# A change to a kernel

A Trainium2 kernel in Tile. Each change is traced through the code before it is run; then its result is given, and at the end why.

## The inputs

From the reference program:

~~~python
kernel_name = 'mk_cond_resid_d1_seqx_r2_c37050'
_drawn_inputs = setup_inputs
def setup_inputs(seed: int=0):
    np.random.seed(seed)
    _w = jnp.asarray
    def _rec_inputs():
        import jax
        import jax.numpy as jnp
        _rk = jax.random.key(seed)
        x = 7.22e-05 + 1 * jax.random.normal(jax.random.fold_in(_rk, 1), (8, 512, 1024), jnp.float32)
        _lenS = 512 - jax.random.randint(jax.random.fold_in(_rk, 7), (8,), 0, max(1, 512 // 4) + 1, jnp.int32)
        _lenS2 = 512 - jax.random.randint(jax.random.fold_in(_rk, 8), (8,), 0, max(1, 512 // 4) + 1, jnp.int32)
        cond_2048 = jax.random.bernoulli(jax.random.fold_in(_rk, 11), 0.5063, (8, 1024)).astype(jnp.float32)
        return (x, cond_2048)
    x, cond_2048 = _rec_inputs()
    def _L0_cond_setup():
        import jax, jax.numpy as jnp
        import numpy as np
        NH = 8
        NEG = -1e+30
        key = jax.random.key(seed)
        k1, k2, k3, k4 = jax.random.split(key, 4)
        B, D, T = (4, 512, 1024)
        x = jax.random.normal(k1, (B, D, T), dtype=jnp.float32)
        mask = jax.random.randint(k2, (B, T), 0, 2).astype(jnp.float32)
        lim = float(np.sqrt(6.0 / (D + D)))
        Wq = jax.random.uniform(k3, (D, D), dtype=jnp.float32, minval=-lim, maxval=lim)
        Wo = jax.random.uniform(k4, (D, D), dtype=jnp.float32, minval=-lim, maxval=lim)
        return {'x': x, 'mask': mask, 'Wq': Wq, 'Wo': Wo}
    _L0_cond_all = _L0_cond_setup()
    _L0_cond_in = {k: v for k, v in _L0_cond_all.items() if k in ('Wq', 'Wo')}
    del _L0_cond_all
    return {'x': x, 'cond_2048': cond_2048, 'L0_cond_Wq': _L0_cond_in['Wq'], 'L0_cond_Wo': _L0_cond_in['Wo']}
def setup_inputs(seed=0):
    import zlib
    import numpy as np
    out = dict(_drawn_inputs(seed))
    spreads = {}
    factors = {}
    for name, (base, spread) in spreads.items():
        noise = np.random.default_rng([zlib.crc32(name.encode()), seed]).standard_normal(out[name].shape)
        drawn = base * np.exp(spread * noise) if base else spread * noise
        out[name] = jnp.asarray(drawn.astype(out[name].dtype))
    for name, factor in factors.items():
        out[name] = (out[name] * factor).astype(out[name].dtype)
    return out
~~~

## The kernel

This version passes the check below.

~~~python
import math
from collections import deque
from contextlib import ExitStack
import concourse.bass as bass
import concourse.tile as tile
from concourse import mybir
from concourse.masks import make_identity
from concourse._compat import with_exitstack
F32 = mybir.dt.float32
AF = mybir.ActivationFunctionType
ALU = mybir.AluOpType
AX = mybir.AxisListType
PSUM = bass.MemoryType.PSUM
NH = 8
NEG = -1e30
@with_exitstack
def kernel_body(
    ctx: ExitStack,
    tc: tile.TileContext,
    x: bass.AP,
    mask: bass.AP,
    wq: bass.AP,
    wo: bass.AP,
    out: bass.AP,
):
    nc = tc.nc
    B, D, T = x.shape
    P = 128
    DK = D // NH
    SCALE = 1.0 / math.sqrt(DK)
    ND = D // P
    NT = T // P
    NB = 512
    NN = T // NB
    R = DK
    const = ctx.enter_context(tc.tile_pool(name="const", bufs=1))
    xp = ctx.enter_context(tc.tile_pool(name="xp", bufs=3))
    p2 = ctx.enter_context(tc.tile_pool(name="p2", bufs=2))
    p3 = ctx.enter_context(tc.tile_pool(name="p3", bufs=3))
    ps_s = ctx.enter_context(tc.tile_pool(name="ps_s", bufs=2, space=PSUM))
    ps_t = ctx.enter_context(tc.tile_pool(name="ps_t", bufs=3, space=PSUM))
    ps_v = ctx.enter_context(tc.tile_pool(name="ps_v", bufs=1, space=PSUM))
    ident = const.tile([P, P], F32, name="ident")
    make_identity(nc, ident)
    wqT = const.tile([P, ND, D], F32, name="wqT")
    woT = const.tile([P, ND, D], F32, name="woT")
    xs, masks, pens = {}, {}, {}
    def load_batch(b):
        xt = xp.tile([P, ND, T], F32, tag="x", name=f"x_{b}")
        for c in range(ND):
            nc.sync.dma_start(xt[:, c, :], x[b, c * P : (c + 1) * P, :])
        cb = p2.tile([P, T], F32, tag="cb", name=f"cb_{b}")
        nc.sync.dma_start(cb, mask[b].partition_broadcast(P))
        pen = p2.tile([P, T], F32, tag="pen", name=f"pen_{b}")
        nc.gpsimd.tensor_scalar(
            pen[R : R + 1, :], cb[R : R + 1, :], 1.0, -NEG, ALU.subtract, ALU.mult
        )
        xs[b], masks[b], pens[b] = xt, cb, pen
    def load_weights(w, wT, nm):
        wn = p2.tile([P, ND, D], F32, tag="wn", name=f"{nm}_n", bufs=1)
        nc.sync.dma_start(wn, w.rearrange("(c p) d -> p c d", p=P))
        for dc in range(ND):
            pt = ps_t.tile([P, NB], F32, tag="t", name=f"{nm}_t{dc}")
            for ec in range(ND):
                nc.tensor.transpose(
                    pt[:, ec * P : (ec + 1) * P], wn[:, ec, dc * P : (dc + 1) * P], ident
                )
            nc.any.tensor_copy(wT[:, dc, :], pt)
    pairs = {}
    def prep_tasks(b, pr):
        qT = p2.tile([P, T], F32, tag="qT", name=f"qT_{b}_{pr}")
        ka = p2.tile([R + 1, 2, T], F32, tag="ka", name=f"ka_{b}_{pr}")
        qa = p2.tile([R + 1, 2, T], F32, tag="qa", name=f"qa_{b}_{pr}")
        v = p2.tile([P, NT, P], F32, tag="v", name=f"v_{b}_{pr}")
        pairs[b, pr] = (ka, qa, v)
        cb, pen = masks[b], pens[b]
        def rows():
            for j in range(2):
                nc.gpsimd.tensor_copy(ka[R : R + 1, j, :], pen[R : R + 1, :])
                nc.gpsimd.tensor_copy(qa[R : R + 1, j, :], cb[R : R + 1, :])
        def project(n):
            cols = slice(n * NB, (n + 1) * NB)
            pq = ps_t.tile([P, NB], F32, tag="t", name=f"pq_{b}_{pr}_{n}")
            for dc in range(ND):
                nc.tensor.matmul(
                    pq,
                    wqT[:, dc, pr * P : (pr + 1) * P],
                    xs[b][:, dc, cols],
                    start=(dc == 0),
                    stop=(dc == ND - 1),
                )
            nc.scalar.copy(qT[:, cols], pq)
            for j in range(2):
                h = slice(j * DK, (j + 1) * DK)
                nc.vector.tensor_tensor(ka[0:DK, j, cols], qT[h, cols], cb[h, cols], ALU.mult)
            nc.gpsimd.tensor_scalar(qa[0:DK, :, cols], ka[0:DK, :, cols], SCALE, None, ALU.mult)
        def values(g):
            pv = ps_t.tile([P, NB], F32, tag="t", name=f"pv_{b}_{pr}_{g}")
            for i in range(NB // P):
                t = g * (NB // P) + i
                nc.tensor.transpose(pv[:, i * P : (i + 1) * P], qT[:, t * P : (t + 1) * P], ident)
            nc.vector.tensor_copy(
                v[:, g * (NB // P) : (g + 1) * (NB // P), :].rearrange("p a b -> p (a b)"), pv
            )
        tasks = [rows] + [lambda n=n: project(n) for n in range(NN)]
        return tasks + [lambda g=g: values(g) for g in range(NN)]
    def scores(u):
        b, pr, j, qc = u
        ka, qa, _ = pairs[b, pr]
        s = ps_s.tile([P, T], F32, tag="s", name="s_%d_%d_%d_%d" % u)
        for n in range(NN):
            nc.tensor.matmul(
                s[:, n * NB : (n + 1) * NB],
                qa[:, j, qc * P : (qc + 1) * P],
                ka[:, j, n * NB : (n + 1) * NB],
                start=True,
                stop=True,
            )
        nmax = p3.tile([P, 1], F32, tag="nmax", name="nmax_%d_%d_%d_%d" % u)
        nc.vector.tensor_reduce(nmax, s, AX.X, ALU.max, negate=True)
        if qc == 0:
            sums[b, pr, j] = p2.tile([P, NT], F32, tag="sum", name=f"sum_{b}_{pr}_{j}")
        e = p3.tile([P, T], F32, tag="e", name="e_%d_%d_%d_%d" % u)
        nc.scalar.activation(
            e, s, AF.Exp, bias=nmax, accum_out=sums[b, pr, j][:, qc : qc + 1]
        )
        es[u] = e
    def turn(u):
        e = es.pop(u)
        eT = p3.tile([P, NT, P], F32, tag="eT", name="eT_%d_%d_%d_%d" % u)
        for g in range(NN):
            pt = ps_t.tile([P, NB], F32, tag="t", name="pt_%d_%d_%d_%d_" % u + str(g))
            for i in range(NB // P):
                k = g * (NB // P) + i
                nc.tensor.transpose(pt[:, i * P : (i + 1) * P], e[:, k * P : (k + 1) * P], ident)
            dst = eT[:, g * (NB // P) : (g + 1) * (NB // P), :].rearrange("p a b -> p (a b)")
            if g == 0:
                nc.vector.tensor_copy(dst, pt)
            else:
                nc.scalar.copy(dst, pt)
        eTs[u] = eT
    def attend(u):
        b, pr, j, qc = u
        eT = eTs.pop(u)
        v = pairs[b, pr][2]
        if qc == 0:
            avs[b, pr, j] = ps_v.tile([P, NT, DK], F32, tag="av", name=f"av_{b}_{pr}_{j}")
        av = avs[b, pr, j]
        for k in range(NT):
            nc.tensor.matmul(
                av[:, qc, :],
                eT[:, k, :],
                v[:, k, j * DK : (j + 1) * DK],
                start=(k == 0),
                stop=(k == NT - 1),
            )
        if qc < NT - 1:
            return
        del avs[b, pr, j]
        rinv = p2.tile([P, NT], F32, tag="rinv", name=f"rinv_{b}_{pr}_{j}")
        nc.vector.reciprocal(rinv, sums.pop((b, pr, j)))
        if j == 0:
            cxs[b, pr] = p2.tile([P, NT, P], F32, tag="cx", name=f"cx_{b}_{pr}")
        cx = cxs[b, pr]
        nc.vector.tensor_tensor(
            cx[:, :, j * DK : (j + 1) * DK],
            av,
            rinv.unsqueeze(2).to_broadcast([P, NT, DK]),
            ALU.mult,
        )
        if j == 0:
            return
        del cxs[b, pr], pairs[b, pr]
        if pr == 0:
            cTs[b] = p2.tile([P, ND, T], F32, tag="cT", name=f"cT_{b}")
        extra.extend(lambda g=g: turn_context(b, pr, cx, g) for g in range(NN))
        if pr == ND - 1:
            extra.extend(lambda ec=ec, n=n: output(b, ec, n) for ec in range(ND) for n in range(NN))
    def turn_context(b, pr, cx, g):
        pc = ps_t.tile([P, NB], F32, tag="t", name=f"pc_{b}_{pr}_{g}")
        for i in range(NB // P):
            nc.tensor.transpose(pc[:, i * P : (i + 1) * P], cx[:, g * (NB // P) + i, :], ident)
        nc.vector.tensor_copy(cTs[b][:, pr, g * NB : (g + 1) * NB], pc)
    def output(b, ec, n):
        cols = slice(n * NB, (n + 1) * NB)
        po = ps_t.tile([P, NB], F32, tag="t", name=f"po_{b}_{ec}_{n}")
        for dc in range(ND):
            nc.tensor.matmul(
                po,
                woT[:, dc, ec * P : (ec + 1) * P],
                cTs[b][:, dc, cols],
                start=(dc == 0),
                stop=(dc == ND - 1),
            )
        o = p3.tile([P, NB], F32, tag="o", name=f"o_{b}_{ec}_{n}")
        nc.vector.tensor_tensor(o, po, xs[b][:, ec, cols], ALU.add)
        nc.gpsimd.dma_start(out[b, ec * P : (ec + 1) * P, cols], o)
    sums, es, eTs, avs, cxs, cTs = {}, {}, {}, {}, {}, {}
    extra = deque()
    order = [(b, pr) for b in range(B) for pr in range(ND)]
    load_weights(wq, wqT, "wq")
    load_batch(0)
    for task in prep_tasks(*order[0]):
        task()
    load_weights(wo, woT, "wo")
    units = [(b, pr, j, qc) for b, pr in order for j in range(2) for qc in range(NT)]
    for i in range(len(units) + 2):
        if i < len(units):
            b, pr, j, qc = units[i]
            if j == 0 and qc == 0:
                if pr == 0 and b + 1 < B:
                    load_batch(b + 1)
                nxt = order.index((b, pr)) + 1
                if nxt < len(order):
                    extra.extend(prep_tasks(*order[nxt]))
            scores(units[i])
        if 1 <= i <= len(units):
            turn(units[i - 1])
        if i >= 2:
            attend(units[i - 2])
        if extra:
            extra.popleft()()
    while extra:
        extra.popleft()()
_INS = ['x', 'cond_2048', 'L0_cond_Wq', 'L0_cond_Wo']
_OUTS = [((8, 512, 1024), 'float32')]
def kernel(**inputs):
    import numpy as _np
    import concourse.bacc as _bacc
    import concourse.tile as _tile
    from concourse import mybir as _mybir
    from concourse.bass_utils import run_bass_kernel_spmd as _run
    nc = _bacc.Bacc("TRN2", target_bir_lowering=False, num_devices=1)
    arrays, args = {}, []
    for name in _INS:
        a = _np.ascontiguousarray(inputs[name])
        arrays[f"in_{name}_dram"] = a
        args.append(nc.dram_tensor(f"in_{name}_dram", a.shape, _mybir.dt.from_np(a.dtype), kind="ExternalInput").ap())
    for i, (shape, dtype) in enumerate(_OUTS):
        dt = _mybir.dt.from_np(_np.dtype(dtype))
        args.append(nc.dram_tensor(f"out_{i}_dram", shape, dt, kind="ExternalOutput").ap())
    with _tile.TileContext(nc) as tc:
        kernel_body(tc, *args)
    r = _run(nc, [arrays], core_ids=[0])
    got = tuple(r.results[0][f"out_{i}_dram"] for i in range(len(_OUTS)))
    return got[0]
~~~

## The check

Each version is built for the chip and then run in the instruction-level simulator with its race detector on. The run must end, and the outputs must be finite and agree with the reference within bounds. A version can fail by a data race, a semaphore race, a deadlock, NaN or inf, wrong values, a read of memory that it has not written, or a refusal by the build. The simulator fills memory that was never written with NaN and refuses most reads of bytes that still belong to an earlier tile. Tile gives a tile its slot at its first write; tiles of one tag take their slots in the order in which the code first writes them, while other ready work may be reordered; a deadlock over slots is found when the kernel is built.

## Change 1, to the kernel above

~~~diff
--- before.py
+++ after.py
@@ -9,10 +9,11 @@
 F32 = mybir.dt.float32
 AF = mybir.ActivationFunctionType
 ALU = mybir.AluOpType
-AX = mybir.AxisListType
 PSUM = bass.MemoryType.PSUM
+DRAM = bass.MemoryType.DRAM
 NH = 8
 NEG = -1e30
+BIG = 3.0e38
 @with_exitstack
 def kernel_body(
     ctx: ExitStack,
@@ -32,196 +33,238 @@
     NT = T // P
     NB = 512
     NN = T // NB
-    R = DK
+    G = NB // P
     const = ctx.enter_context(tc.tile_pool(name="const", bufs=1))
-    xp = ctx.enter_context(tc.tile_pool(name="xp", bufs=3))
-    p2 = ctx.enter_context(tc.tile_pool(name="p2", bufs=2))
-    p3 = ctx.enter_context(tc.tile_pool(name="p3", bufs=3))
-    ps_s = ctx.enter_context(tc.tile_pool(name="ps_s", bufs=2, space=PSUM))
-    ps_t = ctx.enter_context(tc.tile_pool(name="ps_t", bufs=3, space=PSUM))
-    ps_v = ctx.enter_context(tc.tile_pool(name="ps_v", bufs=1, space=PSUM))
+    sb = ctx.enter_context(tc.tile_pool(name="sb", bufs=2))
+    ps = ctx.enter_context(tc.tile_pool(name="ps", bufs=2, space=PSUM))
+    dr = ctx.enter_context(tc.tile_pool(name="dr", bufs=2, space=DRAM))
     ident = const.tile([P, P], F32, name="ident")
     make_identity(nc, ident)
     wqT = const.tile([P, ND, D], F32, name="wqT")
     woT = const.tile([P, ND, D], F32, name="woT")
-    xs, masks, pens = {}, {}, {}
+    def bank(name):
+        return ps.tile([P, NB], F32, tag="t", name=name, bufs=3)
+    turns = [0]
+    def evict(dst, src):
+        turns[0] += 1
+        if turns[0] % 2:
+            nc.scalar.copy(dst, src)
+        else:
+            nc.vector.tensor_copy(dst, src)
+    xs, cqs, ncs, npens = {}, {}, {}, {}
     def load_batch(b):
-        xt = xp.tile([P, ND, T], F32, tag="x", name=f"x_{b}")
+        xs[b] = []
         for c in range(ND):
-            nc.sync.dma_start(xt[:, c, :], x[b, c * P : (c + 1) * P, :])
-        cb = p2.tile([P, T], F32, tag="cb", name=f"cb_{b}")
-        nc.sync.dma_start(cb, mask[b].partition_broadcast(P))
-        pen = p2.tile([P, T], F32, tag="pen", name=f"pen_{b}")
-        nc.gpsimd.tensor_scalar(
-            pen[R : R + 1, :], cb[R : R + 1, :], 1.0, -NEG, ALU.subtract, ALU.mult
-        )
-        xs[b], masks[b], pens[b] = xt, cb, pen
+            xt = sb.tile([P, T], F32, tag="x", name=f"x_{b}_{c}", bufs=2 * ND)
+            nc.sync.dma_start(xt, x[b, c * P : (c + 1) * P, :])
+            xs[b].append(xt)
+        cq = sb.tile([P, NT], F32, tag="cq", name=f"cq_{b}")
+        with nc.allow_non_contiguous_dma(reason="a column of the mask"):
+            nc.sync.dma_start(cq, mask[b].rearrange("(t p) -> p t", p=P))
+        n = sb.tile([P, T], F32, tag="nc", name=f"nc_{b}")
+        nc.sync.dma_start(n, mask[b].partition_broadcast(P))
+        npen = sb.tile([P, T], F32, tag="npen", name=f"npen_{b}")
+        nc.gpsimd.tensor_scalar(npen, n, -1.0, NEG, ALU.add, ALU.mult)
+        nc.gpsimd.tensor_scalar(n, n, -SCALE, None, ALU.mult)
+        cqs[b], ncs[b], npens[b] = cq, n, npen
     def load_weights(w, wT, nm):
-        wn = p2.tile([P, ND, D], F32, tag="wn", name=f"{nm}_n", bufs=1)
+        wn = sb.tile([P, ND, D], F32, tag="eT", name=f"{nm}_n")
         nc.sync.dma_start(wn, w.rearrange("(c p) d -> p c d", p=P))
         for dc in range(ND):
-            pt = ps_t.tile([P, NB], F32, tag="t", name=f"{nm}_t{dc}")
+            pt = bank(f"{nm}_t{dc}")
             for ec in range(ND):
                 nc.tensor.transpose(
                     pt[:, ec * P : (ec + 1) * P], wn[:, ec, dc * P : (dc + 1) * P], ident
                 )
-            nc.any.tensor_copy(wT[:, dc, :], pt)
+            evict(wT[:, dc, :], pt)
     pairs = {}
     def prep_tasks(b, pr):
-        qT = p2.tile([P, T], F32, tag="qT", name=f"qT_{b}_{pr}")
-        ka = p2.tile([R + 1, 2, T], F32, tag="ka", name=f"ka_{b}_{pr}")
-        qa = p2.tile([R + 1, 2, T], F32, tag="qa", name=f"qa_{b}_{pr}")
-        v = p2.tile([P, NT, P], F32, tag="v", name=f"v_{b}_{pr}")
-        pairs[b, pr] = (ka, qa, v)
-        cb, pen = masks[b], pens[b]
-        def rows():
-            for j in range(2):
-                nc.gpsimd.tensor_copy(ka[R : R + 1, j, :], pen[R : R + 1, :])
-                nc.gpsimd.tensor_copy(qa[R : R + 1, j, :], cb[R : R + 1, :])
-        def project(n):
+        qT = sb.tile([P, T], F32, tag="qT", name=f"qT_{b}_{pr}")
+        kT = sb.tile([P, T], F32, tag="kT", name=f"kT_{b}_{pr}")
+        v = sb.tile([P, NT, P], F32, tag="v", name=f"v_{b}_{pr}", bufs=3)
+        pairs[b, pr] = (qT, kT, v)
+        pq = {}
+        def project(n, dcs):
             cols = slice(n * NB, (n + 1) * NB)
-            pq = ps_t.tile([P, NB], F32, tag="t", name=f"pq_{b}_{pr}_{n}")
-            for dc in range(ND):
+            if dcs[0] == 0:
+                pq[n] = bank(f"pq_{b}_{pr}_{n}")
+            for dc in dcs:
                 nc.tensor.matmul(
-                    pq,
+                    pq[n],
                     wqT[:, dc, pr * P : (pr + 1) * P],
-                    xs[b][:, dc, cols],
+                    xs[b][dc][:, cols],
                     start=(dc == 0),
                     stop=(dc == ND - 1),
                 )
-            nc.scalar.copy(qT[:, cols], pq)
+            if dcs[-1] < ND - 1:
+                return
+            nc.vector.tensor_copy(qT[:, cols], pq.pop(n))
+            nc.gpsimd.tensor_tensor(kT[:, cols], qT[:, cols], ncs[b][:, cols], ALU.mult)
+        def values(g):
+            pv = bank(f"pv_{b}_{pr}_{g}")
+            for i in range(G):
+                t = g * G + i
+                nc.tensor.transpose(pv[:, i * P : (i + 1) * P], qT[:, t * P : (t + 1) * P], ident)
+            evict(v[:, g * G : (g + 1) * G, :].rearrange("p a b -> p (a b)"), pv)
+        tasks = [
+            lambda n=n, h=h: project(n, list(range(h * ND // 2, (h + 1) * ND // 2)))
+            for n in range(NN)
+            for h in range(2)
+        ]
+        return tasks + [lambda g=g: values(g) for g in range(NT // G)]
+    ss, ls, eTs, sums, avs, rbs, cTs = {}, {}, {}, {}, {}, {}, {}
+    def scores(u):
+        b, pr, qc = u
+        qT, kT, _ = pairs[b, pr]
+        nm = "%d_%d_%d" % u
+        s = [ps.tile([P, T], F32, tag="s", name=f"s_{nm}_{j}") for j in range(2)]
+        for n in range(NN):
             for j in range(2):
                 h = slice(j * DK, (j + 1) * DK)
-                nc.vector.tensor_tensor(ka[0:DK, j, cols], qT[h, cols], cb[h, cols], ALU.mult)
-            nc.gpsimd.tensor_scalar(qa[0:DK, :, cols], ka[0:DK, :, cols], SCALE, None, ALU.mult)
-        def values(g):
-            pv = ps_t.tile([P, NB], F32, tag="t", name=f"pv_{b}_{pr}_{g}")
-            for i in range(NB // P):
-                t = g * (NB // P) + i
-                nc.tensor.transpose(pv[:, i * P : (i + 1) * P], qT[:, t * P : (t + 1) * P], ident)
-            nc.vector.tensor_copy(
-                v[:, g * (NB // P) : (g + 1) * (NB // P), :].rearrange("p a b -> p (a b)"), pv
+                nc.tensor.matmul(
+                    s[j][:, n * NB : (n + 1) * NB],
+                    qT[h, qc * P : (qc + 1) * P],
+                    kT[h, n * NB : (n + 1) * NB],
+                    start=True,
+                    stop=True,
+                )
+        ss[u] = s
+        ls[u] = [None, None]
+        if qc % G == 0:
+            sums[b, pr, qc // G] = sb.tile([P, 2, G], F32, tag="sum", name=f"sum_{nm}", bufs=3)
+    def logits(u, j):
+        b, pr, qc = u
+        nm = "%d_%d_%d_%d" % (*u, j)
+        l = sb.tile([P, T], F32, tag="l", name=f"l_{nm}", bufs=4)
+        least = sb.tile([P, 1], F32, tag="least", name=f"least_{nm}", bufs=4)
+        nc.vector.tensor_tensor_reduce(
+            l, ss[u][j], npens[b], cqs[b][:, qc : qc + 1], BIG, ALU.add, ALU.min, least
+        )
+        ls[u][j] = (l, least)
+    def exponents(u, j):
+        b, pr, qc = u
+        l, least = ls[u][j]
+        acc = sums[b, pr, qc // G]
+        nc.scalar.activation(
+            l, l, AF.Exp, bias=least, scale=-1.0, accum_out=acc[:, j, qc % G : qc % G + 1]
+        )
+    def turn(u, j, g):
+        b, pr, qc = u
+        half = (b, pr, qc // G)
+        if half not in eTs:
+            eTs[half] = sb.tile([P, 2, NT, NB], F32, tag="eT", name="eT_%d_%d_%d" % half)
+        e = ls[u][j][0]
+        pt = bank("pt_%d_%d_%d_%d_%d" % (*u, j, g))
+        for i in range(G):
+            k = g * G + i
+            nc.tensor.transpose(pt[:, i * P : (i + 1) * P], e[:, k * P : (k + 1) * P], ident)
+        q = qc % G
+        evict(
+            eTs[half][:, j, g * G : (g + 1) * G, q * P : (q + 1) * P],
+            pt.rearrange("p (a b) -> p a b", a=G),
+        )
+    def shares(half):
+        b, pr, hf = half
+        nm = "%d_%d_%d" % half
+        acc = sums.pop(half)
+        pt = bank(f"pr_{nm}")
+        nc.tensor.transpose(pt[: 2 * G, :P], acc.rearrange("p a b -> p (a b)"), ident)
+        ri = sb.tile([2 * G, P], F32, tag="ri", name=f"ri_{nm}")
+        nc.vector.reciprocal(ri, pt[: 2 * G, :P])
+        row = dr.tile([2, NB], F32, tag="row", name=f"row_{nm}")
+        nc.sync.dma_start(row.rearrange("j (g p) -> (j g) p", p=P), ri)
+        rb = sb.tile([P, NB], F32, tag="rb", name=f"rb_{nm}")
+        for j in range(2):
+            nc.sync.dma_start(rb[j * DK : (j + 1) * DK, :], row[j].partition_broadcast(DK))
+        rbs[half] = rb
+    def attend(half, k):
+        b, pr, hf = half
+        nm = "%d_%d_%d" % half
+        v = pairs[b, pr][2]
+        if k == 0:
+            avs[half] = ps.tile([P, NB], F32, tag="av", name=f"av_{nm}", bufs=1)
+        av = avs[half]
+        for j in range(2):
+            h = slice(j * DK, (j + 1) * DK)
+            nc.tensor.matmul(
+                av[h, :], v[:, k, h], eTs[half][:, j, k, :], start=(k == 0), stop=(k == NT - 1)
             )
-        tasks = [rows] + [lambda n=n: project(n) for n in range(NN)]
-        return tasks + [lambda g=g: values(g) for g in range(NN)]
-    def scores(u):
-        b, pr, j, qc = u
-        ka, qa, _ = pairs[b, pr]
-        s = ps_s.tile([P, T], F32, tag="s", name="s_%d_%d_%d_%d" % u)
-        for n in range(NN):
-            nc.tensor.matmul(
-                s[:, n * NB : (n + 1) * NB],
-                qa[:, j, qc * P : (qc + 1) * P],
-                ka[:, j, n * NB : (n + 1) * NB],
-                start=True,
-                stop=True,
+        if k < NT - 1:
+            return
+        if hf == 0:
+            cTs[b, pr] = sb.tile([P, T], F32, tag="cT", name=f"cT_{b}_{pr}", bufs=ND + 2)
+        nc.vector.tensor_tensor(
+            cTs[b, pr][:, hf * NB : (hf + 1) * NB], av, rbs.pop(half), ALU.mult
+        )
+        del avs[half], eTs[half]
+        if hf == NN - 1 and pr == ND - 1:
+            extra.extend(
+                lambda ec=ec, n=n, h=h: output(b, ec, n, h)
+                for ec in range(ND)
+                for n in range(NN)
+                for h in range(2)
             )
-        nmax = p3.tile([P, 1], F32, tag="nmax", name="nmax_%d_%d_%d_%d" % u)
-        nc.vector.tensor_reduce(nmax, s, AX.X, ALU.max, negate=True)
-        if qc == 0:
-            sums[b, pr, j] = p2.tile([P, NT], F32, tag="sum", name=f"sum_{b}_{pr}_{j}")
-        e = p3.tile([P, T], F32, tag="e", name="e_%d_%d_%d_%d" % u)
-        nc.scalar.activation(
-            e, s, AF.Exp, bias=nmax, accum_out=sums[b, pr, j][:, qc : qc + 1]
-        )
-        es[u] = e
-    def turn(u):
-        e = es.pop(u)
-        eT = p3.tile([P, NT, P], F32, tag="eT", name="eT_%d_%d_%d_%d" % u)
-        for g in range(NN):
-            pt = ps_t.tile([P, NB], F32, tag="t", name="pt_%d_%d_%d_%d_" % u + str(g))
-            for i in range(NB // P):
-                k = g * (NB // P) + i
-                nc.tensor.transpose(pt[:, i * P : (i + 1) * P], e[:, k * P : (k + 1) * P], ident)
-            dst = eT[:, g * (NB // P) : (g + 1) * (NB // P), :].rearrange("p a b -> p (a b)")
-            if g == 0:
-                nc.vector.tensor_copy(dst, pt)
-            else:
-                nc.scalar.copy(dst, pt)
-        eTs[u] = eT
-    def attend(u):
-        b, pr, j, qc = u
-        eT = eTs.pop(u)
-        v = pairs[b, pr][2]
-        if qc == 0:
-            avs[b, pr, j] = ps_v.tile([P, NT, DK], F32, tag="av", name=f"av_{b}_{pr}_{j}")
-        av = avs[b, pr, j]
-        for k in range(NT):
-            nc.tensor.matmul(
-                av[:, qc, :],
-                eT[:, k, :],
-                v[:, k, j * DK : (j + 1) * DK],
-                start=(k == 0),
-                stop=(k == NT - 1),
-            )
-        if qc < NT - 1:
-            return
-        del avs[b, pr, j]
-        rinv = p2.tile([P, NT], F32, tag="rinv", name=f"rinv_{b}_{pr}_{j}")
-        nc.vector.reciprocal(rinv, sums.pop((b, pr, j)))
-        if j == 0:
-            cxs[b, pr] = p2.tile([P, NT, P], F32, tag="cx", name=f"cx_{b}_{pr}")
-        cx = cxs[b, pr]
-        nc.vector.tensor_tensor(
-            cx[:, :, j * DK : (j + 1) * DK],
-            av,
-            rinv.unsqueeze(2).to_broadcast([P, NT, DK]),
-            ALU.mult,
-        )
-        if j == 0:
-            return
-        del cxs[b, pr], pairs[b, pr]
-        if pr == 0:
-            cTs[b] = p2.tile([P, ND, T], F32, tag="cT", name=f"cT_{b}")
-        extra.extend(lambda g=g: turn_context(b, pr, cx, g) for g in range(NN))
-        if pr == ND - 1:
-            extra.extend(lambda ec=ec, n=n: output(b, ec, n) for ec in range(ND) for n in range(NN))
-    def turn_context(b, pr, cx, g):
-        pc = ps_t.tile([P, NB], F32, tag="t", name=f"pc_{b}_{pr}_{g}")
-        for i in range(NB // P):
-            nc.tensor.transpose(pc[:, i * P : (i + 1) * P], cx[:, g * (NB // P) + i, :], ident)
-        nc.vector.tensor_copy(cTs[b][:, pr, g * NB : (g + 1) * NB], pc)
-    def output(b, ec, n):
+    pos = {}
+    def output(b, ec, n, h):
         cols = slice(n * NB, (n + 1) * NB)
-        po = ps_t.tile([P, NB], F32, tag="t", name=f"po_{b}_{ec}_{n}")
-        for dc in range(ND):
+        if h == 0:
+            pos[b, ec, n] = bank(f"po_{b}_{ec}_{n}")
+        po = pos[b, ec, n]
+        for dc in range(h * ND // 2, (h + 1) * ND // 2):
             nc.tensor.matmul(
                 po,
                 woT[:, dc, ec * P : (ec + 1) * P],
-                cTs[b][:, dc, cols],
+                cTs[b, dc][:, cols],
                 start=(dc == 0),
                 stop=(dc == ND - 1),
             )
-        o = p3.tile([P, NB], F32, tag="o", name=f"o_{b}_{ec}_{n}")
-        nc.vector.tensor_tensor(o, po, xs[b][:, ec, cols], ALU.add)
+        if h == 0:
+            return
+        o = sb.tile([P, NB], F32, tag="o", name=f"o_{b}_{ec}_{n}", bufs=3)
+        nc.vector.tensor_tensor(o, po, xs[b][ec][:, cols], ALU.add)
         nc.gpsimd.dma_start(out[b, ec * P : (ec + 1) * P, cols], o)
-    sums, es, eTs, avs, cxs, cTs = {}, {}, {}, {}, {}, {}
     extra = deque()
     order = [(b, pr) for b in range(B) for pr in range(ND)]
-    load_weights(wq, wqT, "wq")
-    load_batch(0)
-    for task in prep_tasks(*order[0]):
-        task()
-    load_weights(wo, woT, "wo")
-    units = [(b, pr, j, qc) for b, pr in order for j in range(2) for qc in range(NT)]
-    for i in range(len(units) + 2):
-        if i < len(units):
-            b, pr, j, qc = units[i]
-            if j == 0 and qc == 0:
-                if pr == 0 and b + 1 < B:
-                    load_batch(b + 1)
-                nxt = order.index((b, pr)) + 1
-                if nxt < len(order):
-                    extra.extend(prep_tasks(*order[nxt]))
-            scores(units[i])
-        if 1 <= i <= len(units):
-            turn(units[i - 1])
-        if i >= 2:
-            attend(units[i - 2])
-        if extra:
+    units = [(b, pr, qc) for b, pr in order for qc in range(NT)]
+    with tc.manual_schedule():
+        load_weights(wq, wqT, "wq")
+        load_batch(0)
+        for task in prep_tasks(*order[0]):
+            task()
+        load_weights(wo, woT, "wo")
+        attending = deque()
+        for i in range(len(units) + 2 * G):
+            new = units[i] if i < len(units) else None
+            old = units[i - 1] if 1 <= i <= len(units) else None
+            if new:
+                b, pr, qc = new
+                if qc == 0:
+                    if pr == 2 and b + 1 < B:
+                        load_batch(b + 1)
+                    nxt = order.index((b, pr)) + 1
+                    if nxt < len(order):
+                        extra.extend(prep_tasks(*order[nxt]))
+                scores(new)
+            for t in range(4):
+                j, g = divmod(t, 2)
+                if old:
+                    turn(old, j, g)
+                if new and g == 0:
+                    logits(new, j)
+                if new and g == 1:
+                    exponents(new, j)
+                if t % 2 == 0 and attending:
+                    attend(*attending.popleft())
+                if t % 2 == 1 and extra:
+                    extra.popleft()()
+            if old and old[2] % G == G - 1:
+                half = (old[0], old[1], old[2] // G)
+                shares(half)
+                attending.extend((half, k) for k in range(NT))
+            if old:
+                del ls[old], ss[old]
+        while extra:
             extra.popleft()()
-    while extra:
-        extra.popleft()()
 _INS = ['x', 'cond_2048', 'L0_cond_Wq', 'L0_cond_Wo']
 _OUTS = [((8, 512, 1024), 'float32')]
 def kernel(**inputs):
~~~

### Trace

1. The hunks, in order.
 - Constants: `AX` goes; `DRAM` and `BIG` arrive.
 - Pools: one SBUF pool `sb`, one PSUM pool `ps`, one DRAM pool `dr`; `bank` (tag "t", 3 slots) and `evict` (ScalarE and VectorE in turn).
 - `load_batch`: x as four tiles (8 slots), `cq`, `nc`, `npen`. `load_weights`: borrows tag "eT".
 - `prep_tasks`: `qT`, `kT`, `v` (3 slots); projection in two halves.
 - `scores`, `logits`, `exponents`, `turn`: two heads per unit, queries in halves of 512.
 - `shares`: reciprocal sums through DRAM. `attend`, `output`: transposed context, output in two halves.
 - Driver: `manual_schedule`, four sub-steps per unit.

2. Constants: G=4, NT=8, NN=2, ND=4, DK=64. No printed line still uses `AX` or `R`.

3. Does PSUM fit? "s" is 4 KiB, two banks, times 2 = 4 banks; "t" 3; "av" 1. The total is 8, exactly the banks available.

4. SBUF per partition, in bytes: const 512+8192+8192=16896; x 8·4096=32768 (49664); nc and npen 16384 (66048); eT 2·32768=65536 (131584); qT and kT 16384 (147968); v 3·4096=12288 (160256); l 4·4096=16384 (176640); ri 1024 (177664); rb 4096 (181760); cT 6·4096=24576 (206336); o 3·2048=6144 (212480). With 32-byte padding: cq 64, sum 96, least 128, giving 212768. The Trainium skill's SBUF page puts about 208 KiB, 212992 bytes, as usable after the scratch. That leaves at most 224 bytes. The former kernel sums to 211456 plus 224 = 211680, so growth is 1088. The total fits by the figure available, but a small unseen allocation would break it.

5. Is the mask algebra equal? Before: logit = SCALE·cq·ck·(q·k) + cq·(ck−1)·1e30. Now `n` becomes −SCALE·ck and `npen` is (ck−1)·(−1e30), computed before `n` is overwritten, on the same engine and with Tile tracking the dependency. `kT` is q·(−SCALE·ck), so s = −SCALE·ck·(q·k). If `tensor_tensor_reduce` gives (s+npen)·cq and its minimum started from BIG, then l = −logit and `least` = −max. `scale=-1.0, bias=least` gives exp(logit−max). A query with cq=0 has l=0 throughout, uniform weights as before. Everything stays finite, at most about 1e30.

6. Are that call's operands legal? `ss[u][j]` is the one PSUM input, `npens[b]` is SBUF, and the scale is a [P,1] operand, a form VectorE reads. Argument order and acceptance of a pointer in that position rest on the unseen builder. The names fit the reading in step 5, so no fault is shown.

7. Do the score matmuls collide? Head 0 uses rows 0–63 and head 1 rows 64–127, different row tiles. The PSUM page in the Trainium skill forbids different row tiles writing one bank together; `s[0]` and `s[1]` are separate two-bank tiles. Reuse by the next unit waits for the VectorE reads in `logits`. This closes on the tile list in `scores`.

8. Does `av[h, :]` share a bank wrongly? Head 0 writes partitions 0–63, head 1 64–127, both with start at k=0. The zero region is bank × quadrants, hence {0,1} and {2,3}; neither clears the other. Both use all 128 rows, so they are column tiles only, which may share a bank.

9. Indices: `pt` holds keys by queries; it is stored to `eT[:, j, g*G:(g+1)*G, q*P:(q+1)*P]`. `attend` reads `[:, j, k, :]`, 512 queries, only after four units. Its output is [64 dims, 512 queries], matching `cTs[b, dc]`, which `output` uses as rhs. `acc` as "(a b)" transposes to row j·4+g; `row` is "j (g p)", so `rb` rows 64j..64j+63 carry head j's reciprocals in query order. Eight columns are each written by `exponents` before `shares`.

10. Preparation timing, with i the unit counter. At i=0, six tasks queue, two popped per trip: done at i=2, needed by `scores` at i=8. At the end of a batch, old unit 32b−1 turns at i=32b; its eight attends run i=32b+1..32b+4, two each. The last one, at t=2 of 32b+4, queues 16 outputs. Pops: 1 at +4, 2 each at +5..+7, making 7. At +8 six prep tasks join behind the remaining 9. Trips +8..+11 take 8, +12 takes the last output and first prep, +13 and +14 two each, +15 the last. `scores` needs them at +16, so they arrive just in time, including `values`.

11. Does `load_batch(b+1)` at pr=2 wait on x slots freed later? Its trip is i=32b+16. The residual reads of batch b−1 ended at +12. The eight x slots then hold b and free space. `nc`, `npen` and `cq` of b−1 also have no later readers. Batch b+1's first projection is queued at +24, after the load.

12. Other rings. eT half h is turned at i=4h+1..4h+4 and attended at 4h+5..4h+8; half h+2 first writes at 4h+9, so two slots suffice. Both borrowed weight tiles are consumed before the first eT. `l` holds old and new units, four. `v` of pr is read until 8(pr+1)+4 while pr+2 is written from 8(pr+1)+1: three live, three slots. cT holds four plus at most one new before the outputs finish at +12; six slots. `rb` is freed at 4h+8, before that trip's `shares` needs it. One `av` bank serves consecutive halves.

13. Can the "t" banks deadlock? A batch's outputs begin with h=0 at t=3 of 32b+4. `shares` follows in that trip and takes a bank; then turns at t=0 and t=1 of +5 precede h=1. With fixed rotation of three, the third of those would wait on `po`, released only by later work. Tile allocates from a free pool, so `po` holds one slot and the three short-lived banks pass through the other two, each evicted by an earlier-written instruction. The hazard closes under that allocator. Project halves run at t=1 and t=3, or split across trips, at most one held likewise.

14. Manual order: could an engine queue put a consumer before its producer? Within a sub-step `turn(old)` precedes `logits(new)`, and old's exponents belong to the previous trip. The `row` write precedes both `rb` reads on sync; queue order would not order them, but `row` is a Tile tile and dependencies get semaphores. `attend` at k=7 reads `rb` four trips later. GpSimd's compute operands are all SBUF, and `evict` uses engines able to read PSUM.

15. Tail: i runs to 32B+7 with B=8, so i reaches 263. The last half queues at i=256, attends finish at 260, and the final loop drains the outputs. Each `del` follows its last use: `ls[old]` after both turns, `eTs[half]` after k=7.

16. Weighing: no race, bad index or slot cycle follows from the printed lines. The riskiest new access is the interleaved "t" bank held across `shares`, closed by allocation from a free pool. The leading residual risk is a build refusal, from the small SBUF margin or the fused reduce's signature. The forecast is a pass.

Verdict before the run: it passes the check (chance of passing: 77 in 100).

### Result

The version passed the check. It also gave the right result on a Trainium2 chip.

## Why change 1 passed

A near version deadlocked:

~~~text
DeadlockException: Deadlock detected!
Tile x_2_3_2122 (needed by I-2123, InstDMACopy from kernel.py::59) is waiting for a slot of tag 'x' of pool 'sb' (bufs=8); all of that tag's slots are held by x_0_3_107, x_1_0_506, x_1_1_508, x_1_2_510, x_1_3_512, x_2_0_2116, x_2_1_2118, x_2_2_2120.
Tile o_0_3_0_2324 (needed by I-2325, InstTensorTensor from kernel.py::224) is waiting for a slot of tag 'o' of pool 'sb' (bufs=3); all of that tag's slots are held by o_0_1_1_2161, o_0_2_0_2224, o_0_2_1_2274.
Tile s_1_1_4_1_2349 (needed by I-2351, InstMatmult from kernel.py::124) is waiting for a slot of tag 's' of pool 'ps' (bufs=2); all of that tag's slots are held by s_1_1_3_1_2299, s_1_1_4_0_2348.
[cut]
~~~

From that version to this one:

~~~diff
--- before.py
+++ after.py
@@ -240,5 +240,5 @@
                 b, pr, qc = new
                 if qc == 0:
-                    if pr == 1 and b + 1 < B:
+                    if pr == 2 and b + 1 < B:
                         load_batch(b + 1)
                     nxt = order.index((b, pr)) + 1
~~~

The near version broke at the x ring: tag "x" has 8 slots, two batches of four, and `load_batch(b + 1)` takes the slots of batch b−1, whose last readers are the residual adds in `output`.

Batch 0's 16 output tasks queue at i=36 and are popped by i=44. With `pr == 2` the batch-2 load is written at i=48, after all of them.

With `pr == 1` it is written at i=40, after only 7. The message has x_2_3 waiting with x_0_3 among the holders, while o_0_3_0, whose add reads x_0_3, waits for a slot held by o_0_1_1, o_0_2_0 and o_0_2_1.

The link between them is likely the GpSimd order. The load's `nc.gpsimd.tensor_scalar(npen, ...)` needs the mask broadcast, which the sync queue puts behind x_2_3. The `nc.gpsimd.dma_start(out[...], o)` of task 8, o_0_1_1, and of later tasks comes behind that operation, so no o slot is freed. The count agrees: o_0_1_1 is the first output finished after the load.

The rule comes from code and message: under `tc.manual_schedule()`, a slot's old readers must not depend on work queued behind the load that wants the slot. The stuck version was never built, so no chip ran it; this version gave the right result on the chip.

The trace in hindsight. The forecast was right. Step 11 decided it: the load at 32b+16 follows the last residual read at 32b+12, which is the line the near version moved. It did not follow the GpSimd chain from `npen` to the output DMAs; step 14 checked operand memories there, not that order.

One false count: step 12's "pr+2 is written from 8(pr+1)+1". Four project tasks go first, two per trip, so `values` first writes `v` at 8(pr+1)+2; three slots still suffice.

Steps 4 and 6 rested on unseen allocations and the unseen signature of `tensor_tensor_reduce`. The pass settles both: the build fits and the call is accepted with right values. It also settles the "t" ring doubt of step 13.

To carry over. When a load is moved in a manually ordered kernel, count the trip at which the last reader of the slot it reclaims is written, and check that this reader does not depend on work queued behind the load on any engine, output DMAs included.
